# A change to a kernel

A Trainium2 kernel in Tile. Each change is traced through the code before it is run; then its result is given, and at the end why.

## The inputs

The reference program's inputs, by name, type and shape:

~~~text
x: float32 [8, 2048, 128]
adj: int32 [2048, 2048]
L0_gnn_W: float32 [128, 128]
L0_gnn_a: float32 [256, 1]
L0_gnn_node_weights: float32 [2048]
L0_gnn_node_bias: float32 [2048]
L0_gnn_ln_gamma: float32 [128]
L0_gnn_ln_beta: float32 [128]
L1_gnn_W_q: float32 [128, 128]
L1_gnn_W_k: float32 [128, 128]
L1_gnn_W_v: float32 [128, 128]
L1_gnn_W_o: float32 [128, 128]
L1_gnn_b_o: float32 [128]
L2_gnn_W_self: float32 [128, 128]
L2_gnn_b_self: float32 [128]
L2_gnn_W_neigh: float32 [128, 128]
L2_gnn_b_neigh: float32 [128]
L3_gnn_W: float32 [128, 128]
L3_gnn_a: float32 [256, 1]
~~~

## The kernel

This version passes the check below. Parts that the changes do not touch are left out, as marked.

~~~python
import math
from contextlib import ExitStack
import concourse.bass as bass
import concourse.tile as tile
from concourse import mybir
from concourse.masks import make_identity
from concourse._compat import with_exitstack
F32 = mybir.dt.float32
BF16 = mybir.dt.bfloat16
FP8 = mybir.dt.float8e4
I8 = mybir.dt.int8
I32 = mybir.dt.int32
AF = mybir.ActivationFunctionType
ALU = mybir.AluOpType
AX = mybir.AxisListType
P = 128
# ... lines 17 to 19 left out
HIGHEST = 3.0e38
UP = float(2.0**80)
# ... lines 22 to 47 left out
):
    nc = tc.nc
    B, N, F = x.shape
    T = N // P
    G = T // 4
# ... lines 53 to 55 left out
    const = pool("const", 1)
# ... lines 57 to 59 left out
    ep = pool("ep", 4)
    tp = pool("tp", 2)
    op = pool("op", 1)
    mp = pool("mp", 4)
    mg = pool("mg", 2)
    mtp = pool("mtp", 3)
    bp = pool("bp", 1)
    h0p = pool("h0p", 1)
    sp2 = pool("sp2", 1)
    hp3 = pool("hp3", 4)
# ... lines 70 to 80 left out
    count = [0]
    def new(pool_, tag, s, shape, dt=F32):
        count[0] += 1
        return pool_.tile(list(shape), dt, tag=tag, name=f"{s}_{count[0]}")
    def small(s, shape, dt=F32):
        return new(sl if s.startswith("ln_") else sm, s, s, shape, dt)
    unread = []
    held = [0]
    def psum(s, shape=(P, 4, P), dt=F32, n=1):
        while held[0] + len(unread) + n > 3:
            unread.pop(0)[0]()
        ts = [new(ps2, "ps2", s, shape, dt) for _ in range(n)]
        return ts[0] if n == 1 else ts
    def later(f):
        unread.append([f])
        return unread[-1]
    def settle(item=None):
        for u in [u for u in unread if item is None or u is item]:
# ... lines 99 to 111 left out
    def load_x(b):
        ts = []
        for g in range(G):
            t = new(xp, "x", "x", (P, 4, F))
            nc.sync.dma_start(out=t, in_=x_chunk(b, g))
            ts.append(t)
        xs[b].extend(ts)
    ident = const.tile([P, P], F32, name="ident")
    make_identity(nc, ident)
    ident_bf = const.tile([P, P], BF16, name="ident_bf")
    nc.vector.tensor_copy(ident_bf, ident)
    stack = const.tile([P, HD], F32, name="stack")
    nc.vector.tensor_reduce(
        stack, ident.rearrange("p (g d) -> p d g", g=4), AX.X, ALU.add
    )
    neg_half = const.tile([P, T], F32, name="neg_half")
    nc.gpsimd.memset(neg_half, -0.5)
    def load_w(name, ap):
        t = const.tile([P, P], F32, name=name)
        nc.scalar.dma_start(out=t, in_=ap)
        return t
    def load_row(name, ap):
# ... lines 134 to 140 stand in the diff
    wo = load_w("wo", W_o)
# ... lines 142 to 159 stand in the diff
    nc.vector.tensor_copy(cols, pcol)
    nw1 = const.tile([P, T], F32, name="nw1")
    nc.vector.tensor_scalar(nw1, cols[:, 0:T], 1.0, None, ALU.add)
    nb = cols[:, T : 2 * T]
# ... lines 164 to 176 stand in the diff
    mg_all = [
        dr.tile([P, T, n * P], FP8, tag=f"mg{k}", name=f"mg_all{k}")
        for k, (_, n) in enumerate(GROUPS)
    ]
    dv_all = dr.tile([T, P], F32, tag="dv", name="dv_all")
    hb_all = [dr.tile([P, 4, P], F32, tag=f"hb{g}", name=f"hb_all{g}") for g in range(G)]
# ... lines 183 to 192 stand in the diff
                self.add(weight * max(len(fns) / len(stages), 0.5), *fns)
        @property
        def weight(self):
            return sum(w for w, _ in self)
    def run(steps):
        for _, fns in steps:
            settle()
            for f in fns:
                f()
        settle()
    def merged(a, b, share=1.0):
        out = Steps()
        wa, wb = a.weight, b.weight
        done = 0.0
        k = 0
        for w, fns in a:
            out.add(w, *fns)
            done += w
            gone = sum(v for v, _ in b[:k])
            while k < len(b) and gone / wb < done / wa / share:
                out.add(*((b[k][0],) + tuple(b[k][1])))
                gone += b[k][0]
                k += 1
        for w, fns in b[k:]:
            out.add(w, *fns)
        return out
    def norm_stages(src, dst, relu=False):
        st = {}
        def stats(g):
            s = small("ln_s", (P, 4, 6))
            mv = small("ln_mv", (P, 4, 2))
            t = src(g)
            for k in range(4):
                nc.vector.bn_stats(s[:, k, :], t[:, k, :])
            for k in range(4):
                nc.vector.bn_aggr(mv[:, k, :], s[:, k, :])
            ve = small("ln_ve", (P, 4))
            nc.vector.tensor_scalar(ve, mv[:, :, 1], EPS, None, ALU.add)
            st[g] = (mv, ve)
        def root(g):
            mv, ve = st[g]
            r = small("ln_r", (P, 4))
            nc.gpsimd.tensor_tensor(r, ve, neg_half[:, 0:4], ALU.pow)
            st[g] = (mv, r)
        def apply(g):
            mv, r = st.pop(g)
            t, d = src(g), dst(g)
            for k in range(4):
                nc.vector.tensor_scalar(
                    d[:, k, :], t[:, k, :], mv[:, k, 0:1], r[:, k : k + 1],
                    ALU.subtract, ALU.mult,
                )
        def shift(g):
            mv, r = st[g]
            m = small("ln_m", (P, 4))
            nc.vector.scalar_tensor_tensor(m, mv[:, :, 0], -1.0, r, ALU.mult, ALU.mult)
            st[g] = (m, r)
        def apply_relu(g):
            m, r = st.pop(g)
            t, d = src(g), dst(g)
            for k in range(4):
                nc.scalar.activation(
                    d[:, k, :], t[:, k, :], AF.Relu, bias=m[:, k : k + 1], scale=r[:, k : k + 1]
                )
        return [stats, root, shift, apply_relu] if relu else [stats, root, apply]
    def turn(src, dst, func=AF.Copy, to=None):
        pt = psum("ptr")
        for k in range(4):
            nc.tensor.transpose(pt[:, k, :], src[:, k, 0:P], ident)
        def read():
            nc.scalar.activation(dst, flat(pt), func)
            if to is not None:
                nc.sync.dma_start(out=to, in_=dst)
        later(read)
    def rows_times(srcT, w, name):
        pt = psum(name)
        for k in range(4):
            nc.tensor.matmul(pt[:, k, :], srcT[:, k * P : (k + 1) * P], w, start=True, stop=True)
        return pt
    def along_free(col, dst):
        n = col.shape[1]
        pt = psum("prow", (n, P))
        nc.tensor.transpose(pt, col, ident)
        def read():
            row = small("row", (T, P))[0:n, :]
            nc.vector.tensor_copy(row, pt)
            d = new(dr2, "rowd", "rowd", (T, P))
            nc.sync.dma_start(out=d[0:n, :], in_=row)
            nc.sync.dma_start(
                out=dst, in_=d[0:n, :].rearrange("t p -> (t p)").partition_broadcast(P)
            )
        later(read)
    def gat_scores(st, g, hT, a12):
        if g == 0:
            st["s1"] = small("s1", (P, T))
            st["s2"] = small("s2", (P, T))
            st["s2a"] = small("s2a", (P, T))
            st["s2n"] = small("s2n", (P, T))
        c = slice(4 * g, 4 * g + 4)
        pc = psum("psc", (P, 4, 2))
        for k in range(4):
            nc.tensor.matmul(pc[:, k, :], hT[:, k * P : (k + 1) * P], a12, start=True, stop=True)
        def read():
            nc.vector.tensor_copy(st["s1"][:, c], pc[:, :, 0])
            nc.vector.tensor_copy(st["s2"][:, c], pc[:, :, 1])
            nc.vector.tensor_scalar(st["s2a"][:, c], st["s2"][:, c], ALPHA, None, ALU.mult)
            nc.vector.tensor_scalar(st["s2n"][:, c], st["s2"][:, c], -1.0 / UP, None, ALU.mult)
        later(read)
# ... lines 301 to 311 stand in the diff
        )
    def gat_loop(st, finish, maxima):
        steps = Steps()
        gr = {}
        def fetch(k):
            i0, n = GROUPS[k]
            gr[k] = {"mt": [], "e": {}}
        def fetch_mask(k, half):
            i0, n = GROUPS[k]
            t = new(mtp, "mt", "mg", (P, 8, n * P), FP8)
            nc.sync.dma_start(out=t, in_=mg_all[k][:, half * 8 : half * 8 + 8, :])
            gr[k]["mt"].append(t)
        def maximum(k, q):
            i0, n = GROUPS[k]
            if maxima and q < n:
                gat_maximum(st, i0 + q)
        def shifts(k):
            i0, n = GROUPS[k]
            s1 = st["s1"][:, i0 : i0 + n]
            u = small("gu", (P, 3))[:, 0:n]
            nc.vector.tensor_tensor(u, s1, st["mn"][:, i0 : i0 + n], ALU.subtract)
            m = small("gm", (P, 3))[:, 0:n]
            nc.vector.scalar_tensor_tensor(m, u, ALPHA, u, ALU.mult, ALU.max)
            cab = small("cab", (P, 6))[:, 0 : 2 * n]
            nc.vector.tensor_tensor(cab[:, 0:n], s1, m, ALU.subtract)
            nc.vector.scalar_tensor_tensor(
                cab[:, n : 2 * n], s1, ALPHA, m, ALU.mult, ALU.subtract
            )
            gr[k]["cab"] = cab
        def spread(k):
            n = GROUPS[k][1]
            t = new(abp, "ab", "ab", (P, 2 * n * P))
            along_free(gr[k]["cab"], t)
            gr[k]["a"], gr[k]["b"] = t[:, 0 : n * P], t[:, n * P : 2 * n * P]
        def ahead(k):
            if k >= len(GROUPS):
# ... lines 348 to 396 left out
        def ended(k, jp):
            if jp != T // 2 - 1:
                return
            i0, n = GROUPS[k]
# ... lines 401 to 408 left out
        for fns in ahead(0):
            steps.add(2.0, *fns)
        items = []
        for k in range(len(GROUPS)):
            items += [(k, jp) for jp in range(T // 2)] + [None]
        stages = [low, high, exps, masked, product, ended, closed]
        nxt = []
        for step in range(len(items) + len(stages) - 1):
            fns = []
            if step < len(items) and items[step]:
                k, jp = items[step]
                if jp == 0:
                    nxt = ahead(k + 1)
                if 0 < jp <= len(nxt):
                    fns += nxt[jp - 1]
            for s in reversed(range(len(stages))):
                if 0 <= step - s < len(items) and items[step - s]:
                    fns.append(lambda f=stages[s], a=items[step - s]: f(*a))
            steps.add(2.6, *fns)
        return steps
    def layer0_ahead(b):
        st, h, hT, h2T = {}, {}, {}, {}
        def load(g):
            h[g] = new(hp3, "h", "h", (P, 4, P))
            nc.sync.dma_start(out=h[g], in_=x_chunk(b, g))
        def weigh(g):
            for k in range(4):
                t = 4 * g + k
                nc.gpsimd.tensor_scalar(
                    h[g][:, k, :], h[g][:, k, :], nw1[:, t : t + 1], nb[:, t : t + 1],
                    ALU.mult, ALU.add,
                )
        def turned(g):
            hT[g] = chunk("h0T")
            turn(h.pop(g), hT[g])
        def project(g):
            if g == 0:
                st["haug"] = new(h0p, "h0", "haug", (P, T, P + 1))
                nc.gpsimd.memset(st["haug"][:, :, P : P + 1], 1.0)
            pt = rows_times(hT.pop(g), w0, "ph")
            later(lambda: nc.scalar.copy(st["haug"][:, 4 * g : 4 * g + 4, 0:P], pt))
        def hv(g):
            return st["haug"][:, 4 * g : 4 * g + 4, 0:P]
        def scale(g):
            nc.gpsimd.tensor_tensor(hv(g), hv(g), bc_mid(gam, 4), ALU.mult)
        def shift(g):
            nc.gpsimd.tensor_tensor(hv(g), hv(g), bc_mid(bet, 4), ALU.add)
        def turned2(g):
            h2T[g] = chunk("h0nT")
# ... lines 458 to 464 stand in the diff
            + norm_stages(hv, hv)
            + [scale, shift, turned2, lambda g: gat_scores(st, g, h2T.pop(g), a12_0)],
            1.0,
        )
        return st, steps
    def layer0_maxima(st):
        steps = Steps()
        st["mn"] = None
        for it in range(T):
            steps.add(1.0, lambda it=it: gat_maximum(st, it))
        return steps
    def layer0_loop(b, st, maxima=False):
        xb = xs[b]
        def finish(i0, n, acc, rec):
            hq = new(hpp, "hp", "hp", (P, 3, P))
            ex = new(hpp, "ex", "ex", (P, 3, P))
            for q in range(n):
                nc.vector.scalar_tensor_tensor(
                    hq[:, q, :], acc[:, q, 0:P], rec[:, q : q + 1], st["haug"][:, i0 + q, 0:P],
                    ALU.mult, ALU.add,
                )
            nc.scalar.activation(ex[:, 0:n, :], hq[:, 0:n, :], AF.Exp)
            def add():
                for q in range(n):
                    xg = xb[(i0 + q) // 4][:, (i0 + q) % 4, :]
                    nc.vector.scalar_tensor_tensor(xg, ex[:, q, :], 1.0, xg, ALU.min, ALU.add)
# ... lines 491 to 497 stand in the diff
        qd = [new(dr2, f"qd{g}", "qd", (P, 512)) for g in range(G)]
        kd = [new(dr2, f"kd{g}", "kd", (P, 512)) for g in range(G)]
        vd = [new(dr2, f"vd{g}", "vd", (NH, P, 4, HD)) for g in range(G)]
        attn[b] = (qd, kd, vd)
        ready[b] = 0
        def hdst(g):
            if g not in h:
                h[g] = new(hp3, "h", "h", (P, 4, P))
            return h[g]
        def turned(g):
            hT[g] = chunk("h1T")
            turn(h.pop(g), hT[g], AF.Relu)
            nc.gpsimd.tensor_tensor(xb[g], xb[g], bc_mid(bo1, 4), ALU.add)
        def project(g):
            pq = psum("pq", (P, 512))
            nc.tensor.matmul(pq, wq, hT[g], start=True, stop=True)
            def read_q():
                qs = chunk("qs")
                nc.scalar.activation(qs, pq, AF.Copy, scale=-1.0 / (math.sqrt(HD) * UP))
                nc.sync.dma_start(out=qd[g], in_=qs)
            later(read_q)
            pk = psum("pk", (P, 512))
            nc.tensor.matmul(pk, wk, hT[g], start=True, stop=True)
            def read_k():
                kc = chunk("kc")
                nc.scalar.copy(kc, pk)
                nc.sync.dma_start(out=kd[g], in_=kc)
            later(read_k)
        def project_v(g):
            pv = rows_times(hT.pop(g), wv, "pv")
            def read_v():
                vc = chunk("vc")
                nc.scalar.copy(
                    vc.rearrange("p (h k d) -> p h k d", h=NH, k=4),
                    pv.rearrange("p k (h d) -> p h k d", h=NH),
                )
                nc.sync.dma_start(
                    out=vd[g].rearrange("h p k d -> p h (k d)"),
                    in_=vc.rearrange("p (h c) -> p h c", h=NH),
# ... lines 537 to 549 stand in the diff
        hd = [new(dr2, f"hd{g}", "hd", (P, 512)) for g in range(G)]
        def hdst(g):
            if g not in h:
                h[g] = new(hp3, "h", "h", (P, 4, P))
            return h[g]
        def part0(g):
            if g == 0:
                st["hm"] = new(bp, "big", "hm", (P, T, 3, P), BF16)
# ... lines 558 to 560 left out
        def rest0(g):
            nc.vector.scalar_tensor_tensor(
                h[g], h[g], 0.0, st["hm"][:, 4 * g : 4 * g + 4, 0, :], ALU.max, ALU.subtract
            )
        def part1(g):
            nc.scalar.copy(st["hm"][:, 4 * g : 4 * g + 4, 1, :], h[g])
        def rest1(g):
            nc.vector.tensor_tensor(
                st["hm"][:, 4 * g : 4 * g + 4, 2, :], h[g],
# ... lines 570 to 581 stand in the diff
            st["mt", g, half] = t
        def gather(g, q):
            if q == 0:
                st["pa"] = new(psg, "g", "pagg", (P, 512))
            for j in range(2 * q, 2 * q + 2):
                for s in range(3):
# ... lines 588 to 595 left out
        def mean(g):
            dv = chunk("dv")
            nc.sync.dma_start(
                out=dv,
                in_=dv_all[4 * g : 4 * g + 4, :].rearrange("t p -> (t p)").partition_broadcast(P),
            )
            st["hT"] = chunk("h2T")
            nc.sync.dma_start(out=st["hT"], in_=hd[g])
            st["ag"] = chunk("agT")
            nc.vector.tensor_tensor(st["ag"], st["pa"], dv, ALU.mult)
        def combine(g):
            pt = psum("pn")
            for k in range(4):
                c = slice(k * P, (k + 1) * P)
                nc.tensor.matmul(pt[:, k, :], st["hT"][:, c], wself, start=True, stop=False)
                nc.tensor.matmul(pt[:, k, :], st["ag"][:, c], wneigh, start=False, stop=True)
            hb = chunk("hb")
            nc.sync.dma_start(out=hb, in_=flat(hb_all[g]))
            def read():
                y = chunk("y")
                nc.vector.tensor_tensor(y, flat(pt), hb, ALU.add)
                xg = flat(xb[g])
                nc.vector.scalar_tensor_tensor(xg, y, 0.0, xg, ALU.max, ALU.add)
            later(read)
        agg = Steps()
        agg.add(0.3, lambda: fetch(0, 0))
        for g in range(G):
            for q in range(8):
                fns = []
                if q == 1:
                    fns.append(lambda g=g: fetch(g, 1))
                if q == 4 and g + 1 < G:
                    fns.append(lambda g=g: fetch(g + 1, 0))
                if q == 2 and g:
                    fns.append(lambda g=g: combine(g - 1))
                fns.append(lambda g=g, q=q: gather(g, q))
# ... lines 632 to 639 stand in the diff
            if g not in h:
                h[g] = new(hp3, "h", "h", (P, 4, P))
            return h[g]
        def turned(g):
            hT[g] = chunk("h3T")
# ... lines 645 to 662 stand in the diff
                xg = xb[it // 4][:, it % 4, :]
                nc.vector.scalar_tensor_tensor(
                    xg, acc[:, q, 0:P], rec[:, q : q + 1], xg, ALU.mult, ALU.add
                )
                if it % 4 == 3:
                    g = it // 4
                    nc.sync.dma_start(
                        out=out[b, g * 512 : (g + 1) * 512, :].rearrange("(t p) f -> p t f", p=P),
# ... lines 671 to 677 stand in the diff
        assert ready[b] == G
        qd, kd, vd = attn[b]
        r = slice(hh * HD, (hh + 1) * HD)
        k = new(kp, "ks", "ks", (P, 512))
        v = new(kp, "vv", "vv", (P, T, HD))
        for g in range(G):
# ... lines 684 to 686 left out
    def queries(b, ib, hh):
        t = new(qp, "qr", "qr", (P, 256))
        src = attn[b][0][ib // 2][hh * HD : (hh + 1) * HD, (ib % 2) * 256 : (ib % 2) * 256 + 256]
# ... lines 690 to 692 left out
    def mask_rows(b, it):
        t = new(mp, "pm", "pm", (P, N), I8)
        nc.sync.dma_start(out=t, in_=pm_all[it])
        masks[b, it] = t
    def scores(blk, t):
        b, hh = blk["b"], blk["hh"]
        blk["sc"] = psum("sc", (P, 1024), n=2)
        held[0] += 2
        for g in range(4):
            r = slice(g * HD, (g + 1) * HD)
# ... lines 703 to 709 left out
    def masked_scores(blk, t):
        b = blk["b"]
        e = new(ep, "e", "e", (P, N))
        pm = masks[b, 2 * blk["ib"] + t]
        mh = small("amh", (P, 2))
# ... lines 715 to 720 left out
        nc.vector.tensor_tensor(blk["mn"][:, t : t + 1], mh[:, 0:1], mh[:, 1:2], ALU.min)
        blk["e"].append(e)
    def exponentials(blk, t):
        nc.scalar.activation(
            blk["e"][t], blk["e"][t], AF.Exp, scale=-1.0, bias=blk["mn"][:, t : t + 1],
            accum_out=blk["ao"]["sum"][:, t, blk["hh"] : blk["hh"] + 1],
        )
    def turned(blk, w):
        pt = psum("pt", (P, 4, 2, P))
# ... lines 730 to 735 left out
    def copied(blk, w):
        eT = new(tp, "eT", "eT", (P, 4, 256))
# ... lines 738 to 754 left out
    def finished(blk):
        pair, ib, b, ao = blk["pair"], blk["ib"], blk["b"], blk["ao"]
        p = blk["hh"] // 2
        def copy():
            ao[p] = new(op, f"oT{p}", "oT", (P, 512))
            nc.scalar.copy(ao[p], flat(pair["acc"]))
            if p == 1:
                ao["rec"] = new(op, "rec", "rec", (P, 2, P))
                inv = small("ainv", (P, 2, NH))
                nc.vector.reciprocal(inv, ao["sum"])
                nc.vector.tensor_copy(
                    ao["rec"].rearrange("p t (h d) -> p t h d", h=NH),
                    inv.unsqueeze(3).to_broadcast([P, 2, NH, HD]),
                )
        def gather():
            ao["ps"] = psum("po", (P, 2, 256))
            for h in range(NH):
                nc.tensor.matmul(
                    ao["ps"][h * HD : (h + 1) * HD, 0, :],
                    stack,
                    ao[h // 2][:, (h % 2) * 256 : (h % 2) * 256 + 256],
# ... lines 776 to 778 left out
            for t in range(2):
                nc.tensor.transpose(
                    ao["ps"][:, 1, t * P : (t + 1) * P],
                    ao["rec"][:, t, :],
                    ident,
                )
            ao["weigh"] = later(weighed)
        def inverses():
            if "rT" not in ao:
                ao["rT"] = new(op, "rT", "rT", (P, 256))
                nc.scalar.copy(ao["rT"], ao["ps"][:, 1, :])
        def weighed():
            inverses()
            ao["T"] = new(op, "aoT", "aoT", (P, 256))
            nc.vector.tensor_tensor(ao["T"], ao["ps"][:, 0, :], ao["rT"], ALU.mult)
        def back():
            pw = psum("pwo", (P, 2, P))
            for t in range(2):
                nc.tensor.matmul(
                    pw[:, t, :], ao["T"][:, t * P : (t + 1) * P], wo, start=True, stop=True
# ... lines 799 to 805 stand in the diff
            return [wait, copy]
        return [
            wait, copy, wait, gather, inverses, lambda: settle(ao["weigh"]), wait, back, wait,
            lambda: settle(ao["last"]),
        ]
    blocks = [(b, ib, hh) for b in range(B) for ib in range(N // 256) for hh in range(NH)]
    SUB = 12
    state = {"exp": None, "old": None, "older": None, "ahead": None, "pair": None, "ao": None}
    def block_steps(n):
        blk = {"e": [], "eT": {}}
        def begin():
            if n < len(blocks):
                b, ib, hh = blocks[n]
                blk.update(b=b, ib=ib, hh=hh)
                if n == 0:
                    for t in range(2):
                        mask_rows(0, t)
                    heads(0, 0)
                    state["ahead"] = queries(b, ib, hh)
                blk["q"] = state["ahead"]
                blk["mn"] = small("amn", (P, 2))
                if hh % 2 == 0:
                    state["pair"] = {}
                blk["pair"] = state["pair"]
                if hh == 0:
                    state["ao"] = {"sum": small("asum", (P, 2, NH))}
                blk["ao"] = state["ao"]
            else:
                blk["none"] = True
            state["new"] = blk
        def prefetch():
            if n + 1 < len(blocks):
                b, ib, hh = blocks[n + 1]
                if (b, hh) not in ks_t:
                    heads(b, hh)
                state["ahead"] = queries(b, ib, hh)
                if hh in (2, 3) and (ib < N // 256 - 1 or b + 1 < B):
                    b2, i2 = (b, ib + 1) if ib < N // 256 - 1 else (b + 1, 0)
                    mask_rows(b2, 2 * i2 + hh - 2)
        def real(k):
            return state[k] is not None and "none" not in state[k]
        def sub(t, s):
            def go():
                if t == 0 and s == 0:
                    begin()
# ... lines 851 to 864 left out
                if s in (3, 4) and real("old"):
                    turned(old, 2 * t + s - 3)
                if s in (4, 5) and real("old"):
                    copied(old, 2 * t + s - 4)
                if s == 2 and t == 0:
                    prefetch()
                    if real("older") and older["hh"] % 2 == 1:
                        pending.extend(finished(older))
                if pending:
                    pending.pop(0)()
                if t == 1 and s == 5:
                    state["older"], state["old"] = old, blk
# ... lines 877 to 938 stand in the diff
                lo, hi = max(i0, 4 * g), min(i0 + n, 4 * g + 4)
                if lo < hi:
                    nc.sync.dma_start(
                        out=mt_all[g][:, :, (lo - 4 * g) * P : (hi - 4 * g) * P],
                        in_=mg_all[k][:, :, (lo - i0) * P : (hi - i0) * P],
                    )
    ENGINES = {
        mybir.EngineType.PE,
        mybir.EngineType.DVE,
        mybir.EngineType.Activation,
        mybir.EngineType.Pool,
# ... lines 950 to 964 stand in the diff
        per = SUB * NH * (N // 256)
        LAG = 2 * SUB + 14
        pos = [0]
        def work(side, end):
            first = pos[0]
            side = [
                (w / len(fns), f, k == 0) for w, fns in side for k, f in enumerate(fns)
            ]
            total, done, k = sum(w for w, _, _ in side), 0.0, 0
            def one(w, f, first):
                if first:
                    settle()
                f()
                return w
            while pos[0] < end:
                mains[pos[0]]()
                pos[0] += 1
                want = total * (pos[0] - first) / (end - first)
                while k < len(side) and done <= want:
                    done += one(*side[k])
                    k += 1
            for item in side[k:]:
                one(*item)
            settle()
        sts = {}
        for b in range(B):
# ... lines 991 to 997 stand in the diff
                sts[1], pre = layer0_ahead(1)
                side.extend(pre)
                side.add(0.0, regroup)
            if b + 1 < B:
                xs[b + 1] = []
                side.insert(0 if b else len(side), (0.0, [lambda b=b: gat_rows(sts[b + 1])]))
                top = layer0_maxima(sts[b + 1])
                side.extend(merged(agg, top) if agg else top)
# ... lines 1006 to 1012 stand in the diff
                if loop3:
                    side.extend(merged(loop3, tail, 0.7))
                else:
# ... lines 1016 to 1035 stand in the diff
    "L0_gnn_W",
    "L0_gnn_a",
    "L0_gnn_node_weights",
    "L0_gnn_node_bias",
    "L0_gnn_ln_gamma",
    "L0_gnn_ln_beta",
    "L1_gnn_W_q",
# ... lines 1043 to 1054 left out
def kernel(**inputs):
# ... lines 1056 to 1062 left out
    for name in _INS:
        a = _np.ascontiguousarray(inputs[name])
        arrays[f"in_{name}_dram"] = a
        args.append(
            nc.dram_tensor(
# ... lines 1068 to 1070 left out
    for i, (shape, dtype) in enumerate(_OUTS):
        dt = _mybir.dt.from_np(_np.dtype(dtype))
        args.append(nc.dram_tensor(f"out_{i}_dram", shape, dt, kind="ExternalOutput").ap())
# ... lines 1074 to 1078 left out
~~~

## The check

Each version is built for the chip and then run in the instruction-level simulator with its race detector on. The run must end, and the outputs must be finite and agree with the reference within bounds. A version can fail by a data race, a semaphore race, a deadlock, NaN or inf, wrong values, a read of memory that it has not written, or a refusal by the build. The simulator fills memory that was never written with NaN and refuses most reads of bytes that still belong to an earlier tile. Tile gives a tile its slot at its first write; tiles of one tag take their slots in the order in which the code first writes them, while other ready work may be reordered; a deadlock over slots is found when the kernel is built. The race detector takes semaphore waits and drains, with what follows from them, as order. Queue order serves between TensorE's matmuls and transposes, except in the row-tile case below; on another engine it does not order a compute instruction's write after an earlier compute instruction's read, whatever the distance. It also counts as data races, when nothing orders them, two engines on one PSUM bank and 32-partition quadrant, reads included; two matmuls from different row tiles of one tiling mode into one bank and quadrant; and two Pool instructions in which different Q7 cores both read or both write the same 16 partitions, the cores being counted from each operand's start partition. A wait on an engine's compute instruction covers its earlier compute instructions. Most reads of SBUF or PSUM bytes last written under another tensor's name are refused, padding included.

## Change 1, to the kernel above

~~~diff
--- before.py
+++ after.py
@@ -134,7 +134,15 @@
         t = const.tile([P, P], F32, name=name)
         nc.scalar.dma_start(out=t, in_=ap.partition_broadcast(P))
         return t
+    NR = 2 * T + 4
+    rows = const.tile([NR, P], F32, name="rows")
+    nc.scalar.dma_start(out=rows[0:T], in_=node_w.rearrange("(t p) -> t p", p=P))
+    nc.scalar.dma_start(out=rows[T : 2 * T], in_=node_b.rearrange("(t p) -> t p", p=P))
+    nc.scalar.dma_start(out=rows[2 * T : 2 * T + 2], in_=a0.rearrange("(c f) o -> c (f o)", c=2))
+    nc.scalar.dma_start(out=rows[2 * T + 2 : NR], in_=a3.rearrange("(c f) o -> c (f o)", c=2))
     w0 = load_w("w0", W0)
+    gam = load_row("gam", ln_g)
+    bet = load_row("bet", ln_b)
     wq = load_w("wq", W_q)
     wk = load_w("wk", W_k)
     wv = load_w("wv", W_v)
@@ -142,18 +150,9 @@
     wself = load_w("wself", W_self)
     wneigh = load_w("wneigh", W_neigh)
     w3 = load_w("w3", W3)
-    gam = load_row("gam", ln_g)
-    bet = load_row("bet", ln_b)
     bo1 = load_row("bo1", b_o)
     bself = load_row("bself", b_self)
     bneigh = load_row("bneigh", b_neigh)
-    nc.vector.tensor_scalar(bo1, bo1, -1.0, None, ALU.add)
-    NR = 2 * T + 4
-    rows = const.tile([NR, P], F32, name="rows")
-    nc.scalar.dma_start(out=rows[0:T], in_=node_w.rearrange("(t p) -> t p", p=P))
-    nc.scalar.dma_start(out=rows[T : 2 * T], in_=node_b.rearrange("(t p) -> t p", p=P))
-    nc.scalar.dma_start(out=rows[2 * T : 2 * T + 2], in_=a0.rearrange("(c f) o -> c (f o)", c=2))
-    nc.scalar.dma_start(out=rows[2 * T + 2 : NR], in_=a3.rearrange("(c f) o -> c (f o)", c=2))
     cols = const.tile([P, NR], F32, name="cols")
     pcol = psum("pcol", (P, NR))
     nc.tensor.transpose(pcol, rows, ident[:NR, :NR])
@@ -164,13 +163,15 @@
     a12_0 = cols[:, 2 * T : 2 * T + 2]
     a12_3 = cols[:, 2 * T + 2 : NR]
     w3T = const.tile([P, P], F32, name="w3T")
-    pw3 = psum("pw3", (P, P))
-    nc.tensor.transpose(pw3, w3, ident)
-    nc.vector.tensor_copy(w3T, pw3)
     wa3 = const.tile([P, 2], F32, name="wa3")
-    pwa = psum("pwa", (P, 2))
-    nc.tensor.matmul(pwa, w3, a12_3, start=True, stop=True)
-    nc.vector.tensor_copy(wa3, pwa)
+    def late_constants():
+        nc.vector.tensor_scalar(bo1, bo1, -1.0, None, ALU.add)
+        pw3 = psum("pw3", (P, P))
+        nc.tensor.transpose(pw3, w3, ident)
+        nc.vector.tensor_copy(w3T, pw3)
+        pwa = psum("pwa", (P, 2))
+        nc.tensor.matmul(pwa, w3, a12_3, start=True, stop=True)
+        nc.vector.tensor_copy(wa3, pwa)
     GROUPS = [(0, 3), (3, 3), (6, 3), (9, 3), (12, 2), (14, 2)]
     pm_all = [dr.tile([P, N], I8, tag=f"pm{it}", name=f"pm_all{it}") for it in range(T)]
     mt_all = [dr.tile([P, T, 512], FP8, tag=f"mt{g}", name=f"mt_all{g}") for g in range(G)]
@@ -183,10 +184,11 @@
     class Steps(list):
         def add(self, weight, *fns):
             self.append((weight, fns))
-        def skewed(self, n, stages, weight):
+        def skewed(self, items, stages, weight):
+            n = len(items)
             for step in range(n + len(stages) - 1):
                 fns = [
-                    (lambda f=stages[s], i=step - s: f(i))
+                    (lambda f=stages[s], i=items[step - s]: f(i))
                     for s in reversed(range(len(stages)))
                     if 0 <= step - s < n
                 ]
@@ -301,11 +303,12 @@
     def gat_rows(st):
         st["s2b"] = new(sp2, "s2b", "s2b", (P, N))
         along_free(st["s2n"], st["s2b"])
-    def gat_maximum(st, it):
+    def gat_maximum(st, it, pm=None):
         if st.get("mn") is None:
             st["mn"] = small("mn", (P, T))
-        pm = new(mg, "pm", "pmg", (P, N), I8)
-        nc.sync.dma_start(out=pm, in_=pm_all[it])
+        if pm is None:
+            pm = new(mg, "pm", "pmg", (P, N), I8)
+            nc.sync.dma_start(out=pm, in_=pm_all[it])
         dump = new(op, "dump", "dump", (P, N), BF16)
         nc.vector.tensor_tensor_reduce(
             dump, st["s2b"], pm, UP, HIGHEST, ALU.add, ALU.min, st["mn"][:, it : it + 1]
@@ -458,7 +461,7 @@
             turn(hv(g), h2T[g])
         steps = Steps()
         steps.skewed(
-            G,
+            range(G),
             [load]
             + norm_stages(lambda g: h[g], lambda g: h[g], relu=True)
             + [weigh, turned, project]
@@ -491,7 +494,7 @@
                     nc.vector.scalar_tensor_tensor(xg, hq[:, q, :], 0.0, xg, ALU.max, ALU.add)
             return [add]
         return gat_loop(st, finish, maxima)
-    attn, ready = {}, {}
+    attn, ready, summed = {}, {}, []
     def before_attention(b):
         xb = xs[b]
         h, hT = {}, {}
@@ -537,13 +540,13 @@
                 )
                 ready[b] += 1
             later(read_v)
-        steps = Steps()
-        steps.skewed(
-            G,
-            norm_stages(lambda g: xb[g], hdst) + [turned, project, project_v],
-            1.0,
-        )
-        return steps
+        def some(gs):
+            steps = Steps()
+            steps.skewed(
+                gs, norm_stages(lambda g: xb[g], hdst) + [turned, project, project_v], 1.0
+            )
+            return steps
+        return some
     def layer2(b):
         xb = xs[b]
         st, h = {}, {}
@@ -570,12 +573,16 @@
                 st["hm"][:, 4 * g : 4 * g + 4, 1, :], ALU.subtract,
             )
             del h[g]
-        steps = Steps()
-        steps.skewed(
-            G,
-            norm_stages(lambda g: xb[g], hdst) + [part0, rest0, part1, rest1],
-            4.0,
-        )
+        def some(gs):
+            def begin(g):
+                assert summed.count((b, g)) == 2
+            steps = Steps()
+            steps.skewed(
+                gs,
+                [begin] + norm_stages(lambda g: xb[g], hdst) + [part0, rest0, part1, rest1],
+                4.0,
+            )
+            return steps
         def fetch(g, half):
             t = new(mtp, "mt", "mt", (P, 8, 512), FP8)
             nc.sync.dma_start(out=t, in_=mt_all[g][:, half * 8 : half * 8 + 8, :])
@@ -632,8 +639,8 @@
                 agg.add(0.3, *fns)
             agg.add(0.3, lambda g=g: mean(g))
         agg.add(1.0, lambda: combine(G - 1))
-        return steps, agg
-    def layer3(b):
+        return some, agg
+    def layer3(b, last=False):
         xb = xs[b]
         st, h, hT = {}, {}, {}
         def hdst(g):
@@ -645,18 +652,45 @@
             turn(h.pop(g), hT[g], AF.Relu)
         def project(g):
             if g == 0:
-                st["haug"] = new(bp, "big", "haug", (P, T, P + 1))
+                st["haug"] = new(*((h0p, "h0") if last else (bp, "big")), "haug", (P, T, P + 1))
                 nc.gpsimd.memset(st["haug"][:, :, P : P + 1], 1.0)
             pt = rows_times(hT[g], w3T, "ph3")
             later(lambda: nc.scalar.copy(st["haug"][:, 4 * g : 4 * g + 4, 0:P], pt))
+        def score(g):
+            gat_scores(st, g, hT.pop(g), wa3)
+        def fetch(g):
+            st["pm", g] = new(ep, "e", "pmq", (P, T, 512), I8)
+            for it in range(T):
+                nc.sync.dma_start(
+                    out=st["pm", g][:, it, :], in_=pm_all[it][:, g * 512 : (g + 1) * 512]
+                )
+        def rows(g):
+            if g == 0:
+                st["s2b"] = new(sp2, "s2b", "s2b", (P, N))
+                st["mnq"] = small("mnq", (P, T, G))
+            c = slice(g * 512, (g + 1) * 512)
+            along_free(st["s2n"][:, 4 * g : 4 * g + 4], st["s2b"][:, c])
+        def maxima(g, q):
+            for it in range(4 * q, 4 * q + 4):
+                dump = new(op, "dump", "dump", (P, 512), BF16)
+                nc.vector.tensor_tensor_reduce(
+                    dump, st["s2b"][:, g * 512 : (g + 1) * 512], st["pm", g][:, it, :],
+                    UP, HIGHEST, ALU.add, ALU.min, st["mnq"][:, it, g : g + 1],
+                )
+        def least(g):
+            if g == G - 1:
+                st["mn"] = small("mn", (P, T))
+                nc.vector.tensor_reduce(st["mn"], st["mnq"], AX.X, ALU.min)
+        stages = norm_stages(lambda g: xb[g], hdst) + [turned, project, score]
         pre = Steps()
-        pre.skewed(
-            G,
-            norm_stages(lambda g: xb[g], hdst)
-            + [turned, project, lambda g: gat_scores(st, g, hT.pop(g), wa3)],
-            1.0,
-        )
-        pre.add(1.0, lambda: gat_rows(st))
+        if last:
+            stages = [fetch] + stages + [rows] + [
+                lambda g, q=q: maxima(g, q) for q in range(4)
+            ] + [least]
+            pre = [[(1.0, [lambda f=f, g=g: f(g)]) for f in stages] for g in range(G)]
+        else:
+            pre.skewed(range(G), stages, 1.0)
+            pre.add(1.0, lambda: gat_rows(st))
         def finish(i0, n, acc, rec):
             for q in range(n):
                 it = i0 + q
@@ -671,7 +705,7 @@
                         in_=xb[g],
                     )
             return []
-        return pre, gat_loop(st, finish, True)
+        return pre, gat_loop(st, finish, not last)
     pending = []
     ks_t, vv_t, masks = {}, {}, {}
     def heads(b, hh):
@@ -799,7 +833,10 @@
                 )
             k = 2 * (ib % 2)
             xg = xs[b][ib // 2][:, k : k + 2, :]
-            ao["last"] = later(lambda: nc.vector.tensor_tensor(xg, pw, xg, ALU.add))
+            def add():
+                nc.vector.tensor_tensor(xg, pw, xg, ALU.add)
+                summed.append((b, ib // 2))
+            ao["last"] = later(add)
         def wait():
             pass
         if p == 0:
@@ -877,62 +914,56 @@
             return go
         return [sub(t, s) for t in range(2) for s in range(6)]
     nsum = const.tile([P, T], F32, name="nsum")
-    def mask_steps():
-        steps = Steps()
-        st = {}
-        def one(it):
-            at = new(ep, "e", "adj", (P, N), I32)
-            nc.sync.dma_start(out=at, in_=adj[it * P : (it + 1) * P, :])
-            nb01 = new(op, "dump", "nb01", (P, N), BF16)
-            nc.vector.tensor_scalar(nb01, at, 0.0, None, ALU.is_gt)
-            pmt = new(mp, "pm", "pmt", (P, N), I8)
-            nc.scalar.activation(
-                pmt, nb01, AF.Copy, scale=-64.0, bias=64.0, accum_out=nsum[:, it : it + 1]
-            )
-            nc.sync.dma_start(out=pm_all[it], in_=pmt)
-            gk = next(k for k, (i, n) in enumerate(GROUPS) if i <= it < i + n)
-            i0, n = GROUPS[gk]
-            if it == i0:
-                st["m"] = new(ep, "e", "mst", (P, T, n * P), FP8)
-            c = (it - i0) * P
-            for g in range(T // 8):
-                pt = psum("pmask", (P, 8, P), BF16)
-                for k in range(8):
-                    jt = g * 8 + k
-                    nc.tensor.transpose(pt[:, k, :], nb01[:, jt * P : (jt + 1) * P], ident_bf)
-                dst = st["m"][:, g * 8 : (g + 1) * 8, c : c + P]
-                if g == 0:
-                    nc.vector.tensor_copy(dst, pt, saturate=False)
-                else:
-                    nc.scalar.copy(dst, pt, saturate=False)
-            if it == i0 + n - 1:
-                nc.sync.dma_start(out=mg_all[gk], in_=st["m"])
-        for it in range(T):
-            steps.add(5.0, lambda it=it: one(it))
-        def degrees():
-            cnt = const.tile([P, T], F32, name="cnt")
-            nc.vector.tensor_scalar(cnt, nsum, -1.0 / 64.0, float(N), ALU.mult, ALU.add)
-            has = const.tile([P, T], F32, name="has")
-            nc.vector.tensor_scalar(has, cnt, 0.0, None, ALU.is_gt)
-            deg = const.tile([P, T], F32, name="deg")
-            nc.vector.tensor_scalar(deg, cnt, 1.0, None, ALU.max)
-            dinv = const.tile([P, T], F32, name="dinv")
-            nc.vector.reciprocal(dinv, deg)
-            pt = psum("pdv", (T, P))
-            nc.tensor.transpose(pt, dinv, ident)
-            row = small("row", (T, P))
-            nc.vector.tensor_copy(row, pt)
-            nc.sync.dma_start(out=dv_all, in_=row)
-            for g in range(G):
-                hb = new(hp3, "h", "hbs", (P, 4, P))
-                for k in range(4):
-                    nc.vector.scalar_tensor_tensor(
-                        hb[:, k, :], bneigh, has[:, 4 * g + k : 4 * g + k + 1], bself,
-                        ALU.mult, ALU.add,
-                    )
-                nc.sync.dma_start(out=hb_all[g], in_=hb)
-        steps.add(5.0, degrees)
-        return steps
+    nb01, pmt, mst = {}, {}, {}
+    def mask_turned(it):
+        at = new(ep, "e", "adj", (P, N), I32)
+        nc.sync.dma_start(out=at, in_=adj[it * P : (it + 1) * P, :])
+        nb01[it] = new(tp, "eT", "nb01", (P, N), BF16)
+        nc.vector.tensor_scalar(nb01[it], at, 0.0, None, ALU.is_gt)
+        gk = next(k for k, (i, n) in enumerate(GROUPS) if i <= it < i + n)
+        i0, n = GROUPS[gk]
+        if it == i0:
+            mst[gk] = new(ep, "e", "mst", (P, T, n * P), FP8)
+        c = (it - i0) * P
+        for g in range(T // 8):
+            pt = psum("pmask", (P, 8, P), BF16)
+            for k in range(8):
+                jt = g * 8 + k
+                nc.tensor.transpose(pt[:, k, :], nb01[it][:, jt * P : (jt + 1) * P], ident_bf)
+            def read(g=g, pt=pt):
+                nc.scalar.copy(mst[gk][:, g * 8 : (g + 1) * 8, c : c + P], pt, saturate=False)
+                if g == 1 and it == i0 + n - 1:
+                    nc.sync.dma_start(out=mg_all[gk], in_=mst[gk])
+            later(read)
+    def mask_raised(it):
+        pmt[it] = new(mp, "pm", "pmt", (P, N), I8)
+        nc.scalar.activation(
+            pmt[it], nb01.pop(it), AF.Copy, scale=-64.0, bias=64.0,
+            accum_out=nsum[:, it : it + 1],
+        )
+        nc.sync.dma_start(out=pm_all[it], in_=pmt[it])
+    def degrees():
+        cnt = const.tile([P, T], F32, name="cnt")
+        nc.vector.tensor_scalar(cnt, nsum, -1.0 / 64.0, float(N), ALU.mult, ALU.add)
+        has = const.tile([P, T], F32, name="has")
+        nc.vector.tensor_scalar(has, cnt, 0.0, None, ALU.is_gt)
+        deg = const.tile([P, T], F32, name="deg")
+        nc.vector.tensor_scalar(deg, cnt, 1.0, None, ALU.max)
+        dinv = const.tile([P, T], F32, name="dinv")
+        nc.vector.reciprocal(dinv, deg)
+        pt = psum("pdv", (T, P))
+        nc.tensor.transpose(pt, dinv, ident)
+        row = small("row", (T, P))
+        nc.vector.tensor_copy(row, pt)
+        nc.sync.dma_start(out=dv_all, in_=row)
+        for g in range(G):
+            hb = new(hp3, "h", "hbs", (P, 4, P))
+            for k in range(4):
+                nc.vector.scalar_tensor_tensor(
+                    hb[:, k, :], bneigh, has[:, 4 * g + k : 4 * g + k + 1], bself,
+                    ALU.mult, ALU.add,
+                )
+            nc.sync.dma_start(out=hb_all[g], in_=hb)
     def regroup():
         for k, (i0, n) in enumerate(GROUPS):
             for g in range(G):
@@ -950,15 +981,53 @@
     }
     with tc.manual_schedule(engines=ENGINES):
         st0, pre = layer0_ahead(0)
+        first = Steps()
+        def mask(it):
+            first.add(0.0, lambda: mask_turned(it))
+            first.add(0.0, lambda: mask_raised(it))
+        for k, step in enumerate(pre):
+            first.append(step)
+            if k in (4, 8, 12, 16):
+                mask((k - 4) // 4)
+        first.add(0.0, lambda: gat_rows(st0))
         xs[0] = []
+        first.add(0.0, lambda: mask_turned(4))
+        first.add(0.0, late_constants)
+        for it in range(6):
+            first.add(0.0, lambda it=it: gat_maximum(st0, it, pmt.pop(it)))
+            if it == 0:
+                first.add(0.0, lambda: mask_raised(4))
+            if it == 1:
+                mask(5)
+        run(first)
         load_x(0)
-        masks_all = mask_steps()
-        early, late = Steps(masks_all[:10]), Steps(masks_all[10:])
-        rest = merged(early, pre)
-        rest.add(1.0, lambda: gat_rows(st0))
-        rest.extend(merged(layer0_loop(0, st0, True), late, 0.35))
-        rest.extend(before_attention(0))
-        run(rest)
+        loop = layer0_loop(0, st0)
+        quarters = [before_attention(0)]
+        beside = {}
+        def put(at, *fns):
+            for k, f in enumerate(fns):
+                beside.setdefault(at + k, []).append(f)
+        start = len(loop) - 9 * len(GROUPS) - 6
+        for it in range(6, T):
+            k, q = ((it - 6) // 3, (it - 6) % 3) if it < 12 else (2 + (it - 12) // 2, it % 2)
+            put(
+                start + 9 * k + 3 * q,
+                lambda it=it: mask_turned(it),
+                lambda it=it: mask_raised(it),
+                lambda it=it: gat_maximum(st0, it, pmt.pop(it)),
+            )
+        put(start + 9 * 4, degrees)
+        queue = []
+        for k, step in enumerate(loop):
+            run([step])
+            if k in beside:
+                run([(0.0, beside[k])])
+            for g, group in enumerate((1, 2, 3, 5)):
+                if k == start + 9 * group + 13:
+                    queue.extend(quarters[0]([g]))
+            if queue:
+                run([queue.pop(0)])
+        run(queue)
         mains = []
         for n in range(len(blocks) + 2):
             mains.extend(block_steps(n))
@@ -991,7 +1060,7 @@
             side = Steps()
             if b >= 1:
                 pre2, agg = layer2(b - 1)
-                side.extend(pre2)
+                side.extend(pre2(range(G)))
                 pre3, loop3 = layer3(b - 1)
             else:
                 agg = pre3 = loop3 = None
@@ -1006,7 +1075,7 @@
                 side.add(0.0, lambda b=b: load_x(b + 1))
                 loop0 = layer0_loop(b + 1, sts[b + 1])
                 side.extend(merged(loop0, pre3, 0.85) if pre3 else loop0)
-                tail = before_attention(b + 1)
+                tail = before_attention(b + 1)(range(G))
                 if 0 < b < B - 2:
                     sts[b + 2], pre0 = layer0_ahead(b + 2)
                     tail.extend(pre0)
@@ -1016,20 +1085,26 @@
                     side.extend(tail)
             else:
                 side.extend(agg + pre3 + loop3)
+                pre2, agg = layer2(B - 1)
+                side.extend(pre2(range(G - 1)))
             if b == 0:
                 work(side, per - SUB - 2)
                 sts[2], side = layer0_ahead(2)
             work(side, (b + 1) * per + LAG if b + 1 < B else len(mains))
         assert not pending
-        pre2, agg = layer2(B - 1)
-        pre3, loop3 = layer3(B - 1)
-        rest = Steps(pre2)
-        ahead = list(pre3)
+        pre3, loop3 = layer3(B - 1, True)
+        ahead, queue = list(pre2([G - 1])), []
+        rest = Steps()
         for k, step in enumerate(agg):
             rest.append(step)
-            if k > 13 and k % 9 == 5:
+            if ahead:
                 rest.append(ahead.pop(0))
-        run(rest + ahead + loop3)
+            if queue:
+                rest.append(queue.pop(0))
+            if k > 9 and k % 9 == 3:
+                queue.extend(pre3[k // 9 - 1])
+        assert not ahead
+        run(rest + queue + pre3[G - 1] + loop3)
 _INS = [
     "x",
     "adj",
~~~

### Trace

1. Hunks in order.
 - Constants: `rows`, `gam` and `bet` DMAs move up.
 - `late_constants` wraps the `bo1` decrement, `w3T` and `wa3`.
 - `skewed` takes a list of items.
 - `gat_maximum` takes an optional `pm`.
 - `layer0_ahead` passes `range(G)`; `summed` is new.
 - `before_attention` and `layer2` return `some(gs)`; `layer2` adds `begin`, which asserts `summed`.
 - `layer3(last)`: `haug` in tag "h0", `pmq` in tag "e", maxima by quarter column.
 - `finished`: the final add also appends to `summed`.
 - Masks are split into `mask_turned` (tags "e", "eT"), `mask_raised` (tag "pm") and `degrees`.
 - The prologue is rebuilt with `first`, `beside` and `queue`.
 - The main loop calls `pre2(range(G))`, and at the last b `pre2(range(G - 1))`.
 - The tail interleaves `pre2([G - 1])` and `pre3` with `agg`.

2. Constants. `rows` is filled by four DMAs before `nc.tensor.transpose(pcol, rows, ...)`. `bo1`, `w3T` and `wa3` are first used by `before_attention` and `layer3`. `first.add(0.0, late_constants)` runs inside `run(first)`, ahead of both, so writer precedes reader.

3. Are the prologue masks inserted at steps that exist? `layer0_ahead` has 1 + 4 + 3 + 3 + 4 = 15 stages, so with G = 4 there are 18 steps. k = 4, 8, 12, 16 all exist and give masks 0 to 3.

4. Tag "pm" has 4 buffers. pmt 0 to 3 fill them. `mask_raised(4)` needs a slot, and it is added after `gat_maximum(st0, 0, pmt.pop(0))`, pmt 0's last reader; mask 5 follows the maximum of 1. From row 6 on, each row is turned, raised and reduced before the next. Tag "eT" has 2 buffers and holds at most nb01[4] before `mask_raised(4)` pops it; its 2048 bf16 are 4096 bytes, the same as 4×256 fp32. Tag "e" (4 buffers) holds one `mst`, whose DMA is issued at its group's last row, plus short-lived `adj` tiles. No cycle shows.

5. Do masks arrive before the loop uses them? The loop has len(ahead(0)) + 54 + 6 steps, so `start` is the first item step. Rows 6, 7, 8 are turned at start + 0, 3, 6 and reduced at +2, +5, +8. `ahead(2)` functions run from +10 (jp = 1 of group 1). Rows 9 to 11 end at +17, against +19. Rows 12 and 13 are turned at +18 and +21, ending at +23 against +28. Rows 14 and 15 end at +32 against +37. `degrees` at +36 finds all of `nsum` written.

6. Does a quarter of `before_attention` read x too early? Group k's last item is at 9k + 7, and stage 6 (`closed`) puts it at 9k + 13. The triggers are groups 1, 2, 3, 5 at exactly 9·group + 13, checked after `run([step])`. Group 1 completes rows 0 to 5 (quarter 0), group 2 rows to 8 (quarter 1), group 3 rows to 11, group 5 row 15. What `closed` does is left out, but the step count fits.

7. Can the `begin` assert fire? The last `finished` list of a batch starts in block L + 2 at sub-step 2 and pops one of 10 items per sub-step, so it ends about 24 sub-steps after the batch; LAG is 38. For the last batch, `pre2(range(G - 1))` closes the side list. Loop3 weighs about 156, agg about 12, pre3 about 10 and pre2 about 40, so `begin(2)` falls near 85% of the span, while ib = 5 is summed near 78%. The assert holds, by estimate.

8. The tail: pre3 against agg. agg index 0 is `fetch(0, 0)`; gather (g, q) is index 1 + 9g + q; mean is 9 + 9g; the last combine is 37. `k > 9 and k % 9 == 3` gives k = 12, 21, 30, which hold `combine(0)`, `combine(1)`, `combine(2)`, and `k // 9 - 1` = 0, 1, 2. pre3[0] begins popping at k = 13 with `fetch`, so `stats` reads xb[0] after `settle()` ran combine's read. `pre3[G - 1]` follows index 37. `pmq` is 16×512 = 8192 bytes, equal to an fp32 (P, 2048) tile, and there are four for four buffers. These places hold.

9. The tail: pre2's last quarter against agg. `ahead = list(pre2([G - 1]))` has one item and 1 + 3 + 4 = 8 stages, hence 8 steps: begin, stats, root, apply, part0, rest0, part1, rest1. The loop does `rest.append(step)` first, then `rest.append(ahead.pop(0))`. Resulting order:
 - k = 0: fetch(0,0), begin
 - k = 1: gather q=0, stats
 - k = 2: q=1, root
 - k = 3: q=2, apply
 - k = 4: q=3, part0
 - k = 5: q=4, rest0
 - k = 6: q=5, part1
 - k = 7: q=6, **then** rest1
 - k = 8: q=7.

10. What does gather q = 6 read? `for j in range(2 * q, 2 * q + 2): for s in range(3):` gives j = 12, 13 with s = 0, 1, 2. The matmul operands are in left-out lines, but j and s match `hm`'s shape (P, T, 3, P), whose three parts exist to be summed there. Tiles 12 to 15 are quarter 3. Who writes `st["hm"][:, 12:16, 2, :]`? Only `rest1(3)`, with output `st["hm"][:, 4 * g : 4 * g + 4, 2, :]`. It is issued after gather(0, 6). Parts s = 0 and s = 1 are written in time (after k = 4 and k = 6); s = 2 is one step late.

11. Could anything reorder the two? Dependencies follow code order: the read sees no earlier write of that region, and `rest1` is then a write after a read, which must wait for the matmul. Reordering cannot put it first. In the main loop `pre2(range(G))` is wholly ahead of `agg` in the side list, so only the tail has this order.

12. What do those bytes hold? `hm` is in pool `bp` with one buffer, tag "big", 16·3·128·2 = 12288 bytes per partition. Tile 12, part 2 starts at (12·3 + 2)·256 = 9728. layer3's `haug` there covers 16·129·4 = 8256 bytes and does not reach it. The last writer is the previous batch's `hm`, under another name (`new` numbers each tile). So the read meets bytes that belong to an earlier tile, which the simulator refuses; with no earlier batch they would be NaN.

13. Other tail reads: q = 7 at k = 8 comes after `rest1`. `haug` in "h0" takes the slot of layer 0's last `haug`, long finished with. DVE's `nc.vector.tensor_tensor_reduce` on `pmq` slices takes SBUF operands at partition 0.

14. Weighing: slot cycles and the assert close; the early gather is certain on every schedule, since code order itself puts the read first. It does rest on left-out matmul lines taking `hm[:, j, s, :]`. The forecast is that the build succeeds and the simulator stops at the last batch's gather (0, 6) on bytes of `hm` that `rest1` has not yet written.

Verdict before the run: it reads memory that it has not written, or goes out of bounds (chance of passing: 6 in 100).

### Result

The version read memory that it had not written, or went out of bounds.

~~~text
RuntimeError: Attempt to read data for sbuf tensor hm_9815_46752 (id: 6659) accessed memory that's potentially conflicting with
  - hm_8971_42634 (line 84, id: 6110)
~~~

## Trying a fix

Step 10 found it: hm_9815 is the last batch's `hm`, read at part 2 of quarter 3 while those bytes still belong to hm_8971, the earlier `hm`. The repair must queue `rest1` ahead of gather (0, 6); popping `ahead` before each agg step does that.

~~~diff
--- before.py
+++ after.py
@@ -1097,7 +1097,7 @@
         rest = Steps()
         for k, step in enumerate(agg):
-            rest.append(step)
             if ahead:
                 rest.append(ahead.pop(0))
+            rest.append(step)
             if queue:
                 rest.append(queue.pop(0))
~~~

At k = 7 `rest1` now precedes gather q = 6, so all three parts of tiles 12 to 15 are written before their first read, and Tile adds the wait. `begin` still follows the whole main loop. No tile is added and `pre3` keeps its places after the combines, so slot risk is small. The main risk is a fault later in the tail, in the `pmq` maxima or the last loop, which this stop hid. Chance of passing: 86 in 100.

The patched version passed the check.

The run confirms the order: with `ahead` popped first the simulator gets through the tail and the later steps that the stop had hidden, though nothing was run on a chip. The patch cures the fault. It only swaps two appends within one pass of the loop, so the last quarter is still interleaved with the gathers before the one that needs it, and no part of the change is given up. The printed code shows no second place to mend.

## Why change 1 failed

The rule, from the check, is that the simulator refuses most reads of bytes that still belong to an earlier tile. Tile takes the dependencies from code order, so it makes a read wait only for a write that stands before it. Before the change, `run(rest + ahead + loop3)` had `rest = Steps(pre2)`, all quarters, before any gather.

A chip would be harmed too: by the code the matmul would add a stale remainder from an earlier `hm`, probably a small error (not run).

The trace in hindsight. The forecast was right, by the right cause. Steps 9 and 10 decided it, with step 12 naming the earlier tile. Step 7 is false in four numbers. `skewed` adds `weight * max(len(fns) / len(stages), 0.5)`, and at most 3 of the 8 stages of `pre2(range(G - 1))` share a step, so each of its steps weighs 2: "pre2 about 40" should be 10 steps of 2 = 20. "pre3 about 10" should be about 6, 5 for its nine skewed steps and 1 for `gat_rows`. "so `begin(2)` falls near 85%" uses these weights and leaves out the opening `pre2(range(G))`, 11 steps of 2 = 22; the point is about (22 + 174 + 4) / 216, near 93%, before the unseen `ahead` weights. "`ib = 5` is summed near 78%" should be (288 + 24 - 38) / 370, near 74%. Together the corrections widen the margin. The first run reached the simulator, so the `summed` assert and slot deadlock doubts are settled, and the patched version passed with the same tail places for `pre3`. Step 10's operands and step 6's `closed` rested on left-out lines.

To carry over. When a producer's stages are interleaved with its consumer one pair per step, list both by index and check for every chunk that each stage that writes bytes of it stands before the first consumer step that reads those bytes, including the order within one pair.
